# A change to a kernel

A Trainium2 kernel in raw Bass. Each change is traced through the code before it is run; then its result is given, and at the end why.

## The inputs

From the reference program:

~~~python
kernel_name = 'mk_gnn_resnorm_d4_gnn_r64_8779f1'
~~~

The reference program's inputs, by name, type and shape:

~~~text
x: float32 [50000, 256]
src: int32 [25000]
dst: int32 [25000]
edge_attr_3: float32 [25000, 3]
L0_gnn_W1: float32 [512, 512]
L0_gnn_b1: float32 [512]
L0_gnn_W2: float32 [512, 256]
L0_gnn_b2: float32 [256]
L1_gnn_W: float32 [256, 256]
L1_gnn_a_src: float32 [8, 32]
L1_gnn_a_dst: float32 [8, 32]
L1_gnn_edge_W: float32 [256, 3]
L1_gnn_edge_b: float32 [256]
L1_gnn_bias: float32 [256]
L2_gnn_Wv: float32 [256, 256]
L2_gnn_bv: float32 [256]
L2_gnn_wq: float32 [256]
L2_gnn_bq: float32 []
L2_gnn_wk: float32 [256]
L2_gnn_bk: float32 []
L3_gnn_W_conv: float32 [256, 128]
L3_gnn_b_conv: float32 [128]
L3_gnn_W_lin: float32 [128, 256]
L3_gnn_b_lin: float32 [256]
~~~

## The kernel

This version passes the check below. Parts that the changes do not touch are left out, as marked.

~~~python
from collections import namedtuple
from contextlib import ExitStack
import concourse.bass as bass
from concourse import mybir
F32 = mybir.dt.float32
F32R = mybir.dt.float32r
BF16 = mybir.dt.bfloat16
I32 = mybir.dt.int32
ALU = mybir.AluOpType
ACT = mybir.ActivationFunctionType
AX = mybir.AxisListType
P = 128
NODES = 50000
EDGES = 25000
FEAT = 256
HIDDEN = 512
# ... lines 17 to 21 left out
HC = HIDDEN // P
UNROLL = 4
TILES = -(-EDGES // (P * UNROLL)) * UNROLL
# ... lines 25 to 27 left out
MAP_COLS = -(-NODES // P)
PLAIN_COLS = NODES // P
TAIL = NODES - PLAIN_COLS * P
BATCH = 15
PIECE = 5
NOWHERE = 1 << 20
LOW = -1.0e30
EPS = 1e-5
Tile = namedtuple("Tile", "t slot pair turn")
ScanSpace = namedtuple("ScanSpace", "total between carry")
class Memory:
    pass
def tile_at(g, u, lag, unroll=UNROLL, tiles=TILES):
    t = g * unroll + (u - lag)
# ... lines 42 to 50 stand in the diff
        with eng.Fori(peeled, bodies) as g:
            for u in range(unroll):
                step(g, u)
    for u in range(lag):
        step(bodies + u // unroll, u % unroll)
def wait(eng, sem, value):
    if not (isinstance(value, int) and value <= 0):
        eng.wait_ge(sem, value)
def hold(eng, sem, value):
    if not (isinstance(value, int) and value <= 0):
        eng.wait_ge(sem, value)
        eng.nop(nofuse=True)
def col(ap, t, n=1):
    return ap[:, t:t + n] if isinstance(t, int) else ap[:, bass.ds(t, n)]
def tile_rows(ap, t):
    return ap[t * P:(t + 1) * P, :] if isinstance(t, int) else ap[bass.ds(t * P, P), :]
class Chain:
    def __init__(self, eng, sem, base=0):
        self.eng, self.sem, self.base, self.n = eng, sem, base, 0
    def __call__(self, ins):
        self.n += 1
        ins.then_inc(self.sem, 1)
        self.eng.wait_ge(self.sem, self.base + self.n)
# ... lines 74 to 86 left out
def build(nc, d, out):
    ctx = ExitStack()
    with ctx:
        def sb(name, shape, dt=F32):
            return ctx.enter_context(nc.sbuf_tensor(name, shape, dt))
        def dram(name, shape, dt=F32):
            return nc.dram_tensor(name, shape, dt).ap()
        bank = [ctx.enter_context(nc.psum_tensor(f"bank{i}", [P, 512], F32)) for i in range(8)]
# ... lines 95 to 139 left out
def weights(nc, d, m, sb):
    m.w1, m.w2 = sb("w1", [P, 2, 2 * FC, HIDDEN], F32R), sb("w2", [P, 2, HC, FEAT], F32R)
# ... lines 142 to 149 left out
    rows = ("b2", "bias", "bv", "bl", "q_row", "k_row")
    m.b2, m.bias, m.bv, m.res_bias, m.q_row, m.k_row = (sb(n + "_all", [P, FEAT]) for n in rows)
# ... lines 152 to 155 left out
    with (ctx, nc.Block() as block):
# ... lines 157 to 160 left out
        w1, w2 = tmp("w1", [P, 2 * FC, HIDDEN]), tmp("w2", [P, HC, FEAT])
# ... lines 162 to 166 left out
        stats = tmp("bias_stats", [P, 6])
# ... lines 168 to 171 left out
        loads = [
# ... lines 173 to 176 left out
            (m.bias[:], d.L1_bias.partition_broadcast(P)),
# ... lines 178 to 184 left out
        def _(sp):
            with nc.allow_non_contiguous_dma("columns of small vectors"):
                for to, frm in loads:
                    sp.dma_start(to, frm).then_inc(s.load_done, 16)
            sp.wait_ge(s.parts_done, 1)
            sp.dma_start(m.b1_parts[:], b1_split[:].rearrange("o k n -> o (k n)")).then_inc(s.parts_in, 16)
            for to, parts in ((m.res_parts, res_split), (m.bias_parts, bias_split), (m.bv_parts, bv_split)):
                sp.dma_start(to[:], parts[:].rearrange("o k n -> o (k n)")).then_inc(s.parts_in, 16)
# ... lines 193 to 220 left out
        def _(dve):
            link = Chain(dve, s.dve_chain)
            def split(row, parts, n):
                link(dve.tensor_copy(parts[:, 0, :], row))
                link(dve.tensor_tensor(rest[:, 0:n], row, parts[:, 0, :], ALU.subtract))
                link(dve.tensor_copy(parts[:, 1, :], rest[:, 0:n]))
                link(dve.tensor_tensor(rest[:, 0:n], rest[:, 0:n], parts[:, 1, :], ALU.subtract))
                return dve.tensor_copy(parts[:, 2, :], rest[:, 0:n])
            dve.wait_ge(s.load_done, 16 * len(loads))
            link(dve.tensor_tensor(w1[:, 0:FC, :], w1[:, 0:FC, :], w1[:, FC:2 * FC, :], ALU.subtract))
            dve.tensor_copy(m.w1[:, 0], w1[:])
            link(dve.tensor_copy(m.w2[:, 0], w2[:]))
            dve.tensor_tensor(m.w1[:, 1], w1[:], m.w1[:, 0].bitcast(F32), ALU.subtract)
            dve.tensor_tensor(m.w2[:, 1], w2[:], m.w2[:, 0].bitcast(F32), ALU.subtract)
# ... lines 235 to 243 left out
            link(dve.bn_stats(stats[:], m.bias[:]))
            dve.nop(nofuse=True)
            link(dve.bn_aggr(m.bias_mv[:], stats[:]))
            dve.tensor_scalar(m.bias_var_eps[:], m.bias_mv[:, 1:2], EPS, None, ALU.add)
            link(split(b1_row[:], b1_split, HIDDEN))
            link(split(m.bias[0:1, :], bias_split, FEAT))
# ... lines 250 to 309 left out
def structure(nc, d, m, outer):
# ... lines 311 to 314 left out
    with ctx:
        def sb(name, shape, dt=F32):
            return ctx.enter_context(nc.sbuf_tensor(name, shape, dt))
# ... lines 318 to 330 left out
        with nc.Block() as block:
            @block.sync
            def _(sp):
                for to, frm, off in flat:
                    sp.dma_start(to[:], frm[off:off + EPAD].rearrange("(b r e) -> r b e", b=BLOCKS, e=P))\
# ... lines 336 to 354 left out
            def _(dve):
# ... lines 356 to 358 left out
                for to, frm in ((dst, dst_i), (prev, prev_i), (nxt, next_i), (src, src_i), (eid, id_i)):
                    ins = dve.tensor_copy(to[:], frm[:])
# ... lines 361 to 400 left out
            def _(pe):
# ... lines 402 to 405 left out
                        ins = pe.transpose(m.bank[2 + k // 2][0:HEADS, at:at + ROWS], opens[:, b, k, :],
                                           m.ident[0:ROWS, 0:ROWS])
                ins.then_inc(s.opens_ready, 1)
                scan_rows_pe(pe, m, s, w, 1, 0, False)
                scan_rows_pe(pe, m, s, w, 1, 1, True)
                pe.wait_ge(s.cols_ready, 1)
                for k, rows in enumerate(cols):
                    for b in range(BLOCKS):
                        at = (k % 2) * TILES + b * ROWS
                        ins = pe.transpose(m.bank[4 + k // 2][:, at:at + ROWS], rows[:, b, :],
                                           m.ident[0:ROWS, 0:ROWS])
                ins.then_inc(s.cols_done, 1)
def load_key(sp, m, s, key, k):
    hold(sp, s.sel_done, k.t - (UNROLL - 1))
# ... lines 420 to 448 stand in the diff
             "zero_done", "map_staged"] + NORM_SEMS
    rings = ["src_in", "dst_in", "key_in", "src_out", "state_out", "map_out"]
    ctx, s = phase(nc, "edge_mlp", names, rings)
    with ctx:
        def sb(name, shape, dt=F32):
            return ctx.enter_context(nc.sbuf_tensor("mlp_" + name, shape, dt))
        idx = sb("idx", [P, UNROLL, 2], I32)
        map_at, map_val = sb("map_at", [P, UNROLL], I32), sb("map_val", [P, UNROLL], I32)
        xs, xd = sb("xs", [P, UNROLL, FEAT]), sb("xd", [P, UNROLL, FEAT])
        key = sb("key", [P, UNROLL, P + 1])
        x_high, x_low = sb("x_high", [P, 2, 2 * FEAT], F32R), sb("x_low", [P, 2, 2 * FEAT], F32R)
        h_high, h_low = sb("h_high", [P, 2, HIDDEN], F32R), sb("h_low", [P, 2, HIDDEN], F32R)
        same, cont = sb("same", [P, UNROLL, P], F32R), sb("cont", [P, UNROLL, P])
        aggT = sb("aggT", [P, 2, HC, P])
        a_high, a_low = sb("a_high", [P, 2, HC, P], F32R), sb("a_low", [P, 2, HC, P], F32R)
        res, y, rows = sb("res", [P, UNROLL, FEAT]), sb("y", [P, UNROLL, FEAT]), sb("rows", [P, UNROLL, FEAT])
        v = norm_space(sb)
        p_tr, p_hid, p_agg, p_out = (m.bank[2 * i:2 * i + 2] for i in range(4))
        with nc.Block() as block:
            @block.gpsimd
            def _(pool):
# ... lines 470 to 493 left out
                                                bounds_check=NODES - 1, oob_is_err=False)\
                            .then_inc(s.map_out[k.slot], 16)
                    if k := tile_at(g, u, 1):
                        hold(pool, s.dst_in[k.slot], 16 * (k.turn + 1))
                        hold(pool, s.y_done, k.t - (UNROLL - 1))
                        pool.tensor_tensor(res[:, k.slot, :], xd[:, k.slot, :], m.b2[:], ALU.add).then_inc(s.res_done, 1)
                run_steps(pool, step, 1)
                for slot in range(UNROLL):
                    pool.wait_ge(s.map_out[slot], 16 * (TILES // UNROLL))
            @block.sync
            def _(sp):
                def step(g, u):
                    if k := tile_at(g, u, 0):
                        load_key(sp, m, s, key, k)
# ... lines 508 to 517 stand in the diff
            @block.tensor
            def _(pe):
                def products(out_ap, high, low, w, start):
                    for c in range(len(high)):
                        for j, (a, b) in enumerate(((high[c], w[:, 0, c, :]), (high[c], w[:, 1, c, :]), (low[c], w[:, 0, c, :]))):
                            ins = pe.matmul(out_ap, a, b, start=start and c == 0 and j == 0,
                                            stop=c == len(high) - 1 and j == 2)
                    return ins
                def step(g, u):
                    if k := tile_at(g, u, 0):
                        pe.wait_ge(s.src_in[k.slot], 16 * (k.turn + 1))
                        pe.wait_ge(s.dst_in[k.slot], 16 * (k.turn + 1))
                        wait(pe, s.low_done, k.t - 1)
                        for c in range(FC):
# ... lines 532 to 535 left out
                        ins.then_inc(s.tr_done, 1)
                    if k := tile_at(g, u, 1):
                        wait(pe, s.relu_low_done, k.t - 1)
                        pe.matmul(p_hid[k.pair][:], m.ones3[:], m.b1_parts[:], start=True, stop=False)
                        pe.wait_ge(s.low_done, k.t + 1)
                        cut = [slice(c * P, (c + 1) * P) for c in range(2 * FC)]
                        products(p_hid[k.pair][:], [x_high[:, k.pair, c] for c in cut], [x_low[:, k.pair, c] for c in cut],
                                 m.w1, False).then_inc(s.hid_done, 1)
                    if k := tile_at(g, u, 2):
                        pe.wait_ge(s.relu_low_done, k.t + 1)
                        pe.wait_ge(s.sel_done, k.t + 1)
                        wait(pe, s.carry_done, k.t - 1)
                        for c in range(HC):
                            for part in (h_high, h_low):
# ... lines 550 to 567 stand in the diff
                        act.copy(x_high[:, k.pair, :], p_tr[k.pair][:]).then_inc(s.high_done, 1)
                    if k := tile_at(g, u, 1):
# ... lines 570 to 594 stand in the diff
                        dve.scalar_tensor_tensor(y[:, k.slot, :], p_out[k.pair][:, 0:FEAT], col(m.rdeg, k.t),
                                                 res[:, k.slot, :], ALU.mult, ALU.add).then_inc(s.y_done, 1)
# ... lines 597 to 614 stand in the diff
    alpha, beta, gamma = out
    bm, bv = m.bias_mv[0:n, 0:1], m.bias_mv[0:n, 1:2]
    dve.wait_ge(s.aff_root, base + 1)
    link(dve.reciprocal(r1, root))
    link(dve.scalar_tensor_tensor(t, mean, bm, cov, ALU.mult, ALU.subtract))
    link(dve.tensor_tensor(t, t, r1, ALU.mult))
    link(dve.tensor_tensor(u, r1, r1, ALU.mult))
    link(dve.tensor_tensor(u, u, var, ALU.mult))
    link(dve.scalar_tensor_tensor(u, t, -2.0, u, ALU.mult, ALU.add))
    dve.tensor_scalar(cov, u, bv, None, ALU.add).then_inc(s.aff_ask, 1)
    link(dve.tensor_tensor(t, r1, mean, ALU.mult))
    link(dve.tensor_scalar(t, t, bm, -1.0, ALU.add, ALU.mult))
    dve.wait_ge(s.aff_root, base + 2)
    link(dve.reciprocal(beta, root))
# ... lines 629 to 633 left out
    link(dve.reciprocal(r3, root))
def affine_roots(act, s, m, n, base, var, cov, root):
    for k, v in enumerate((var, cov, cov)):
        act.wait_ge(s.aff_ask, base + k + 1)
        act.activation(root, v, ACT.Sqrt, bias=m.eps[0:n]).then_inc(s.aff_root, 1)
def untouched_nodes(nc, d, m, out, n, first, tiles, unroll, batch, piece):
    main = tiles > 1
    pieces, slots = unroll // piece, min(2 * piece, unroll)
    names = ["seen", "dve_chain", "aff_ask", "aff_root", "scalars_done", "scaled", "tr_done", "evac_done",
             "proj_done", "bn_done", "mv_done", "root_done", "recip_done", "rows_done", "bn2_done",
# ... lines 644 to 646 left out
    with ctx:
        tag = "main_" if main else "tail_"
        def sb(name, shape, dt=F32):
            return ctx.enter_context(nc.sbuf_tensor(tag + name, shape, dt))
        xin = sb("xin", [n, unroll, FEAT])
        stats, junk = sb("stats", [n, 2, 6]), sb("junk", [n, 2, FEAT])
# ... lines 653 to 656 left out
        ystats, mv = sb("ystats", [n, 2, 6]), sb("mv", [n, 2, 2])
        root, rstd, shift = sb("root", [n, 2, 1]), sb("rstd", [n, 2, 1]), sb("shift", [n, 2, 1])
# ... lines 659 to 661 left out
        x_at = d.x[first:first + n * tiles, :].rearrange("(p k) f -> p (k f)", p=n)
        out_at = out[first:first + n * tiles, :].rearrange("(p k) f -> p (k f)", p=n)
        def at(g, u, lag):
            return tile_at(g, u, lag, unroll, tiles)
        def steps(eng, step, lag):
            run_steps(eng, step, lag, unroll, tiles)
        def batch_of(g, u, lag):
            v = u - lag
            return g * (unroll // batch) + v // batch, v % unroll // batch, v % batch
# ... lines 671 to 674 left out
        with nc.Block() as block:
            @block.sync
            def _(sp):
                def step(g, u):
                    if (k := at(g, u, 0)) and u % piece == 0:
                        hold(sp, s.x3_done, k.t - unroll + piece)
# ... lines 681 to 683 left out
                    if (k := at(g, u, B + 3)) and v % piece == piece - 1:
                        slot = (v % slots) // piece
                        hold(sp, s.rows_done, k.t + 1)
# ... lines 687 to 691 left out
                stores = tiles // piece
# ... lines 693 to 695 left out
            def _(pool):
# ... lines 697 to 704 left out
                def put_away(t, slot, turn):
# ... lines 706 to 708 left out
                    to = m.idx_l1[:, t - 5:t - 4, 0] if isinstance(t, int) else m.idx_l1[:, bass.ds(t - 5, 1), 0]
                    pool.tensor_copy(to, pos[:, slot:slot + 1])
                def step(g, u):
                    if u % 2 == 1:
                        j = u // 2
                        look_up(g * (unroll // 2) + j, j % 5, g * (unroll // 10) + j // 5)
                if main:
                    steps(pool, step, 0)
                    done = tiles // 2
# ... lines 718 to 723 left out
            def _(act):
                def step(g, u):
# ... lines 726 to 728 left out
                    if k := at(g, u, B):
# ... lines 730 to 732 left out
                        act.activation(x3[:, k.pair, :], xin[:, k.slot, :], ACT.Identity,
                                       bias=aff[:, slot, 2, i:i + 1], scale=aff[:, slot, 0, i:i + 1])\
# ... lines 735 to 740 left out
                    if k := at(g, u, B + 2):
                        act.wait_ge(s.mv_done, k.t + 1)
                        wait(act, s.recip_done, k.t - 1)
                        act.activation(root[:, k.pair, :], mv[:, k.pair, 1:2], ACT.Sqrt, bias=m.eps[0:n])\
                           .then_inc(s.root_done, 1)
                    if k := at(g, u, B + 3):
                        v = u - (B + 3)
                        slot = v % slots
                        act.wait_ge(s.recip_done, k.t + 1)
                        if v % piece == 0:
                            wait(act, s.out_done[slot // piece], 16 * (k.t // (2 * piece)) if isinstance(k.t, int)
                                 else 16 * (g * (unroll // (2 * piece)) + v // (2 * piece)))
                        act.activation(yrows[:, slot, :], p_out[k.pair][0:n, 0:FEAT], ACT.Identity,
                                       bias=shift[:, k.pair, :], scale=rstd[:, k.pair, :]).then_inc(s.rows_done, 1)
                steps(act, step, B + 3)
            @block.tensor
            def _(pe):
                def step(g, u):
# ... lines 759 to 765 left out
                    if k := at(g, u, B + 2):
                        pe.wait_ge(s.evac_done, k.t + 1)
                        wait(pe, s.rows_done, k.t - 1)
# ... lines 769 to 775 left out
            def _(dve):
                def step(g, u):
                    if k := at(g, u, 0):
# ... lines 779 to 782 left out
                        dve.bn_stats(stats[:, k.pair, :], xin[:, k.slot, :]).then_inc(s.bn_done, 1)
                        dve.scalar_tensor_tensor(junk[:, k.pair, :], xin[:, k.slot, :], 1.0 / FEAT, m.bias[0:n], ALU.mult, ALU.mult,
                                                 accum_out=mom[:, slot, 2, i:i + 1])
                        hold(dve, s.bn_done, k.t + 1)
                        dve.bn_aggr(mom[:, slot, 0:2, i], stats[:, k.pair, :]).then_inc(s.seen, 1)
# ... lines 788 to 799 left out
                    if k := at(g, u, B):
                        _, slot, i = batch_of(g, u, B)
                        dve.wait_ge(s.scaled, k.t + 1)
                        dve.scalar_tensor_tensor(x3[:, k.pair, :], m.bias[0:n], aff[:, slot, 1, i:i + 1],
                                                 x3[:, k.pair, :], ALU.mult, ALU.add).then_inc(s.x3_done, 1)
                    if k := at(g, u, B + 2):
                        dve.wait_ge(s.proj_done, k.t + 1)
                        wait(dve, s.bn2_done, k.t - 1)
                        dve.bn_stats(ystats[:, k.pair, :], p_out[k.pair][0:n, 0:FEAT]).then_inc(s.bn2_done, 1)
                        wait(dve, s.root_done, k.t - 1)
                        hold(dve, s.bn2_done, k.t + 1)
                        dve.bn_aggr(mv[:, k.pair, :], ystats[:, k.pair, :]).then_inc(s.mv_done, 1)
                    if k := at(g, u, B + 3):
                        dve.wait_ge(s.root_done, k.t + 1)
                        wait(dve, s.rows_done, k.t - 1)
                        link = Chain(dve, s.norm_chain, k.t)
                        link(dve.reciprocal(rstd[:, k.pair, :], root[:, k.pair, :]))
                        dve.scalar_tensor_tensor(shift[:, k.pair, :], mv[:, k.pair, 0:1], -1.0, rstd[:, k.pair, :],
                                                 ALU.mult, ALU.mult).then_inc(s.recip_done, 1)
                steps(dve, step, B + 3)
def gather_pos(pool, m, s, k, to, table, idx, ready):
    pool.indirect_dma_start(to, None, table, bass.IndirectOffsetOnAxis(ap=idx, axis=0),
                            bounds_check=EPAD - 1, oob_is_err=False).then_inc(ready, 16)
def gat_scores(nc, d, m):
    names = ["idx_staged", "bn_done", "seen", "root_done", "recip_done", "scal_done", "put_done", "x1_done", "tr_done", "evac_done",
# ... lines 825 to 828 left out
    with ctx:
        def sb(name, shape, dt=F32):
            return ctx.enter_context(nc.sbuf_tensor("gs_" + name, shape, dt))
# ... lines 832 to 834 left out
        stats, mom, junk = sb("stats", [P, 2, 6]), sb("mom", [P, UNROLL, 3]), sb("junk", [P, 2, FEAT])
        root, rstd, scal = sb("root", [P, 2, 1]), sb("rstd", [P, 2, 1]), sb("scal", [P, UNROLL, 2])
# ... lines 837 to 841 left out
        with nc.Block() as block:
            @block.sync
            def _(sp):
# ... lines 845 to 858 left out
                run_steps(sp, step, 4)
# ... lines 860 to 862 left out
            def _(pool):
# ... lines 864 to 876 left out
                run_steps(pool, step, 0)
            @block.scalar
            def _(act):
                def step(g, u):
                    if k := tile_at(g, u, 1):
                        act.wait_ge(s.seen, k.t + 1)
                        wait(act, s.recip_done, k.t - 1)
                        act.activation(root[:, k.pair, :], mom[:, k.slot, 1:2], ACT.Sqrt, bias=m.eps[:]).then_inc(s.root_done, 1)
                    if k := tile_at(g, u, 2):
                        act.wait_ge(s.scal_done, k.t + 1)
                        wait(act, s.tr_done, k.t - 1)
                        act.activation(x1[:, k.pair, :], xs[:, k.slot, :], ACT.Identity, bias=scal[:, k.slot, 1:2],
                                       scale=scal[:, k.slot, 0:1]).then_inc(s.x1_done, 1)
# ... lines 890 to 899 left out
                run_steps(act, step, 4)
                affine_roots(act, s, m, P, 0, m.row_stat[:, 1, :], m.row_stat[:, 2, :], root_all[:])
            @block.tensor
            def _(pe):
                def step(g, u):
# ... lines 905 to 914 left out
                    if k := tile_at(g, u, 4):
# ... lines 916 to 925 left out
                        for i, (rows, wgt) in enumerate(linear):
                            pe.matmul(p_lin[k.pair][:, 0:HEADS], rows, wgt, start=i == 0, stop=i == len(linear) - 1)
# ... lines 928 to 931 left out
                run_steps(pe, step, 4)
            @block.vector
            def _(dve):
# ... lines 935 to 938 left out
                def step(g, u):
                    if k := tile_at(g, u, 1):
# ... lines 941 to 943 left out
                        dve.bn_stats(stats[:, k.pair, :], xs[:, k.slot, :]).then_inc(s.bn_done, 1)
                        dve.scalar_tensor_tensor(junk[:, k.pair, :], xs[:, k.slot, :], 1.0 / FEAT, m.bias[:], ALU.mult, ALU.mult,
                                                 accum_out=mom[:, k.slot, 2:3])
                        hold(dve, s.bn_done, k.t + 1)
                        dve.bn_aggr(mom[:, k.slot, 0:2], stats[:, k.pair, :]).then_inc(s.seen, 1)
                    if k := tile_at(g, u, 2):
                        dve.wait_ge(s.root_done, k.t + 1)
                        wait(dve, s.x1_done, k.t - (UNROLL - 1))
                        dve.reciprocal(rstd[:, k.pair, :], root[:, k.pair, :]).then_inc(s.recip_done, 1)
                        dve.wait_ge(s.recip_done, k.t + 1)
                        dve.scalar_tensor_tensor(scal[:, k.slot, 0:1], rstd[:, k.pair, :], col(m.untouched, k.t),
                                                 col(m.touched, k.t), ALU.mult, ALU.add)
                        dve.scalar_tensor_tensor(scal[:, k.slot, 1:2], mom[:, k.slot, 0:1], rstd[:, k.pair, :],
                                                 col(neg_un, k.t), ALU.mult, ALU.mult).then_inc(s.scal_done, 1)
                        to = m.row_stat[:, :, k.t] if isinstance(k.t, int) else \
                            m.row_stat[:, :, bass.ds(k.t, 1)].rearrange("p k o -> p (k o)")
                        dve.tensor_copy(to, mom[:, k.slot, :]).then_inc(s.put_done, 1)
                    if k := tile_at(g, u, 4):
# ... lines 962 to 970 left out
                        to = m.score[:, k.t, :] if isinstance(k.t, int) else \
                            m.score[:, bass.ds(k.t, 1), :].rearrange("p o h -> p (o h)")
                        dve.tensor_tensor(to, red[:, k.pair, :], p_lin[k.pair][:, 0:HEADS], ALU.add)\
                           .then_inc(s.score_done, 1)
                run_steps(dve, step, 4)
# ... lines 976 to 989 left out
def softmax_rows(dve, link, act_exp, m, s, w, score, run, spread, heads, n):
    scan_rows(dve, link, m, s, w, score, run, heads, n, "max")
    scan_rows(dve, link, m, s, w, run, spread, heads, n + 1, "back")
    link(dve.tensor_tensor(score, score, spread, ALU.subtract))
# ... lines 994 to 999 left out
        def sb(name, shape, dt=F32):
            return ctx.enter_context(nc.sbuf_tensor("sm_" + name, shape, dt))
# ... lines 1002 to 1049 left out
        def sb(name, shape, dt=F32):
            return ctx.enter_context(nc.sbuf_tensor("sq_" + name, shape, dt))
# ... lines 1052 to 1094 left out
def select(dve, m, s, key, same, cont, k, weight=None):
    dve.wait_ge(s.key_in[k.slot], 16 * (k.turn + 1))
    wait(dve, s.agg_done, k.t - (UNROLL - 1))
    dve.tensor_scalar(cont[:, k.slot, :], key[:, k.slot, 1:P + 1], key[:, k.slot, 0:1], None, ALU.is_equal)
    if weight is None:
        ins = dve.tensor_scalar(same[:, k.slot, :], key[:, k.slot, 1:P + 1], col(m.dst, k.t), None, ALU.is_equal)
    else:
        ins = dve.tensor_scalar(same[:, k.slot, :], key[:, k.slot, 1:P + 1], col(m.dst, k.t), col(weight, k.t),
                                ALU.is_equal, ALU.mult)
    ins.then_inc(s.sel_done, 1)
def carry_over(dve, s, aggT, cont, p_agg, k, chunks, user_done):
    dve.wait_ge(s.agg_done, k.t + 1)
    wait(dve, user_done, k.t - 1)
    dve.wait_ge(s.sel_done, k.t + 1)
    wait(dve, s.carry_done, k.t)
    for c in range(chunks):
        ins = dve.scalar_tensor_tensor(aggT[:, k.pair, c, :], cont[:, k.slot, :], aggT[:, 1 - k.pair, c, P - 1:P],
                                       p_agg[k.pair][:, c * P:(c + 1) * P], ALU.mult, ALU.add)
    ins.then_inc(s.carry_done, 1)
def gat_sum(nc, d, m):
    names = ["sel_done", "weigh_done", "agg_done", "carry_done", "y_done", "zero_done", "k_done"] + NORM_SEMS
    ctx, s = phase(nc, "gat_sum", names, ["key_in", "h_in", "own_in", "state_out"])
    with ctx:
        def sb(name, shape, dt=F32):
            return ctx.enter_context(nc.sbuf_tensor("gc_" + name, shape, dt))
        key, same, cont = sb("key", [P, UNROLL, P + 1]), sb("same", [P, UNROLL, P]), sb("cont", [P, UNROLL, P])
        h, own, msg = sb("h", [P, UNROLL, FEAT]), sb("own", [P, UNROLL, FEAT]), sb("msg", [P, 2, FEAT])
        aggT, junk, rows = sb("aggT", [P, 2, FC, P]), sb("junk", [P, 2, FEAT]), sb("rows", [P, UNROLL, FEAT])
        v = norm_space(sb)
        p_agg, p_y = m.bank[0:2], m.bank[2:2 + UNROLL]
        with nc.Block() as block:
            @block.sync
            def _(sp):
                def step(g, u):
                    if k := tile_at(g, u, 0):
                        load_key(sp, m, s, key, k)
                        hold(sp, s.weigh_done, k.t - (UNROLL - 1))
                        sp.dma_start(h[:, k.slot, :], tile_rows(m.h_src, k.t)).then_inc(s.h_in[k.slot], 16)
                    if k := tile_at(g, u, 2):
                        hold(sp, s.y_done, k.t - (UNROLL - 1))
                        sp.dma_start(own[:, k.slot, :], tile_rows(m.state[1], k.t)).then_inc(s.own_in[k.slot], 16)
                    if k := tile_at(g, u, 8):
                        hold(sp, s.rows_done, k.t + 1)
                        sp.dma_start(tile_rows(m.state[2], k.t), rows[:, k.slot, :]).then_inc(s.state_out[k.slot], 16)
                run_steps(sp, step, 8)
                for slot in range(UNROLL):
                    sp.wait_ge(s.state_out[slot], 16 * (TILES // UNROLL))
            @block.scalar
            def _(act):
                def step(g, u):
                    if k := tile_at(g, u, 6):
                        norm_root(act, m, s, v, k)
# ... lines 1147 to 1153 stand in the diff
                def step(g, u):
                    if k := tile_at(g, u, 4):
                        wait(pe, s.rows_done, k.t - (UNROLL - 1))
                        pe.matmul(p_y[k.slot][:, 0:FEAT], m.ones3[:], m.bias_parts[:], start=True, stop=False)
                        pe.wait_ge(s.own_in[k.slot], 16 * (k.turn + 1))
                        pe.matmul(p_y[k.slot][:, 0:FEAT], m.ident[:], own[:, k.slot, :], start=False, stop=False)
                        pe.wait_ge(s.carry_done, k.t + 1)
                        for c in range(FC):
                            ins = pe.matmul(p_y[k.slot][:, c * P:(c + 1) * P], aggT[:, k.pair, c, :], m.ident[:],
                                            start=False, stop=c == FC - 1)
                        ins.then_inc(s.y_done, 1)
                    if k := tile_at(g, u, 2):
                        pe.wait_ge(s.weigh_done, k.t + 1)
                        pe.wait_ge(s.sel_done, k.t + 1)
                        wait(pe, s.carry_done, k.t - 1)
                        for c in range(FC):
                            ins = pe.matmul(p_agg[k.pair][:, c * P:(c + 1) * P], msg[:, k.pair, c * P:(c + 1) * P],
                                            same[:, k.slot, :], start=True, stop=True)
                        ins.then_inc(s.agg_done, 1)
                run_steps(pe, step, 4)
            @block.vector
            def _(dve):
                dve.memset(aggT[:, 1, :, P - 1], 0.0).then_inc(s.zero_done, 1)
                dve.wait_ge(s.zero_done, 1)
                def step(g, u):
                    if k := tile_at(g, u, 8):
                        wait(dve, s.k_done, k.t - 1)
                        dve.wait_ge(s.rows_done, k.t + 1)
                        dve.scalar_tensor_tensor(junk[:, k.pair, :], rows[:, k.slot, :], 1.0, m.k_row[:], ALU.mult, ALU.mult,
                                                 accum_out=col(m.k_dst, k.t)).then_inc(s.k_done, 1)
                    if k := tile_at(g, u, 3):
                        carry_over(dve, s, aggT, cont, p_agg, k, FC, s.y_done)
                    if k := tile_at(g, u, 5):
                        dve.wait_ge(s.y_done, k.t + 1)
                        norm_stats(dve, s, v, p_y[k.slot][:, 0:FEAT], k)
                    if k := tile_at(g, u, 1):
                        select(dve, m, s, key, same, cont, k)
# ... lines 1191 to 1198 left out
                    if k := tile_at(g, u, 6):
                        norm_shift(dve, s, v, k)
                run_steps(dve, step, 8)
# ... lines 1202 to 1211 left out
def scalar_scores(nc, d, m):
    ctx, s = phase(nc, "scalar_scores", ["idx_staged", "scaled", "x2_done", "q_done"], ["x_in", "src_in", "x2_out"])
    with ctx:
        def sb(name, shape, dt=F32):
            return ctx.enter_context(nc.sbuf_tensor("ss_" + name, shape, dt))
# ... lines 1217 to 1219 left out
        with nc.Block() as block:
            @block.sync
            def _(sp):
# ... lines 1223 to 1228 left out
                run_steps(sp, step, 5)
# ... lines 1230 to 1232 left out
            def _(pool):
# ... lines 1234 to 1236 left out
                run_steps(pool, step, 0)
            @block.scalar
            def _(act):
                def step(g, u):
                    if k := tile_at(g, u, 3):
                        act.wait_ge(s.src_in[k.slot], 16 * (k.turn + 1))
                        wait(act, s.x2_done, k.t - 1)
                        act.activation(ax[:, k.pair, :], xs[:, k.slot, :], ACT.Identity, bias=col(gamma, k.t),
                                       scale=col(alpha, k.t)).then_inc(s.scaled, 1)
                run_steps(act, step, 3)
            @block.vector
            def _(dve):
                def step(g, u):
                    if k := tile_at(g, u, 4):
                        wait(dve, s.x2_out[k.slot], 16 * k.turn)
                        dve.wait_ge(s.scaled, k.t + 1)
                        dve.scalar_tensor_tensor(x2[:, k.slot, :], m.bias[:], col(beta, k.t), ax[:, k.pair, :],
# ... lines 1254 to 1258 left out
                run_steps(dve, step, 4)
def scalar_sum(nc, d, m):
    names = ["sel_done", "agg_done", "carry_done", "y_done", "zero_done", "scaled", "res_done"] + NORM_SEMS
    ctx, s = phase(nc, "scalar_sum", names, ["key_in", "x_in", "own_in", "state_out", "res_out"])
    with ctx:
        def sb(name, shape, dt=F32):
            return ctx.enter_context(nc.sbuf_tensor("sc_" + name, shape, dt))
        key, same, cont = sb("key", [P, UNROLL, P + 1]), sb("same", [P, UNROLL, P]), sb("cont", [P, UNROLL, P])
        xs, own = sb("xs", [P, UNROLL, FEAT]), sb("own", [P, UNROLL, FEAT])
        aggT, rows = sb("aggT", [P, 2, FC, P]), sb("rows", [P, UNROLL, FEAT])
        z, res = sb("z", [P, UNROLL, FEAT]), sb("res", [P, UNROLL, FEAT])
        v = norm_space(sb)
        p_agg, p_y = m.bank[0:2], m.bank[2:2 + UNROLL]
        with nc.Block() as block:
            @block.sync
            def _(sp):
                def step(g, u):
                    if k := tile_at(g, u, 0):
                        load_key(sp, m, s, key, k)
# ... lines 1278 to 1287 left out
                run_steps(sp, step, 9)
# ... lines 1289 to 1292 left out
            def _(pool):
                def step(g, u):
                    if k := tile_at(g, u, 8):
                        hold(pool, s.rows_done, k.t + 1)
                        hold(pool, s.res_out[k.slot], 16 * k.turn)
                        pool.tensor_tensor(res[:, k.slot, :], rows[:, k.slot, :], m.res_bias[:], ALU.add).then_inc(s.res_done, 1)
                run_steps(pool, step, 8)
            @block.scalar
            def _(act):
                def step(g, u):
                    if k := tile_at(g, u, 6):
                        norm_root(act, m, s, v, k)
                    if k := tile_at(g, u, 8):
                        wait(act, s.state_out[k.slot], 16 * k.turn)
                        act.wait_ge(s.rows_done, k.t + 1)
                        act.activation(z[:, k.slot, :], rows[:, k.slot, :], ACT.Copy, scale=col(m.dinv, k.t)).then_inc(s.scaled, 1)
# ... lines 1309 to 1315 stand in the diff
                def step(g, u):
                    if k := tile_at(g, u, 4):
                        wait(pe, s.rows_done, k.t - (UNROLL - 1))
                        pe.matmul(p_y[k.slot][:, 0:FEAT], m.ones3[:], m.bv_parts[:], start=True, stop=False)
                        pe.wait_ge(s.own_in[k.slot], 16 * (k.turn + 1))
                        pe.matmul(p_y[k.slot][:, 0:FEAT], m.ident[:], own[:, k.slot, :], start=False, stop=False)
                        pe.wait_ge(s.carry_done, k.t + 1)
                        for c in range(FC):
                            ins = pe.matmul(p_y[k.slot][:, 0:FEAT], aggT[:, k.pair, c, :], m.wv[:, c, :],
                                            start=False, stop=c == FC - 1)
                        ins.then_inc(s.y_done, 1)
                    if k := tile_at(g, u, 2):
                        pe.wait_ge(s.x_in[k.slot], 16 * (k.turn + 1))
                        pe.wait_ge(s.sel_done, k.t + 1)
                        wait(pe, s.carry_done, k.t - 1)
                        for c in range(FC):
                            ins = pe.matmul(p_agg[k.pair][:, c * P:(c + 1) * P], xs[:, k.slot, c * P:(c + 1) * P],
                                            same[:, k.slot, :], start=True, stop=True)
                        ins.then_inc(s.agg_done, 1)
                run_steps(pe, step, 4)
            @block.vector
            def _(dve):
                dve.memset(aggT[:, 1, :, P - 1], 0.0).then_inc(s.zero_done, 1)
                dve.wait_ge(s.zero_done, 1)
                def step(g, u):
                    if k := tile_at(g, u, 3):
                        carry_over(dve, s, aggT, cont, p_agg, k, FC, s.y_done)
                    if k := tile_at(g, u, 5):
                        dve.wait_ge(s.y_done, k.t + 1)
                        norm_stats(dve, s, v, p_y[k.slot][:, 0:FEAT], k)
                    if k := tile_at(g, u, 1):
                        select(dve, m, s, key, same, cont, k, m.attn2)
                    if k := tile_at(g, u, 6):
                        norm_shift(dve, s, v, k)
                run_steps(dve, step, 6)
def gcn(nc, d, m, out):
# ... lines 1352 to 1354 left out
    with ctx:
        def sb(name, shape, dt=F32):
            return ctx.enter_context(nc.sbuf_tensor("gn_" + name, shape, dt))
        idx, out_idx = sb("idx", [P, UNROLL], I32), sb("out_idx", [P, UNROLL], I32)
        key, same, cont = sb("key", [P, UNROLL, P + 1]), sb("same", [P, UNROLL, P]), sb("cont", [P, UNROLL, P])
        xs, own, res = sb("xs", [P, UNROLL, FEAT]), sb("own", [P, UNROLL, FEAT]), sb("res", [P, UNROLL, FEAT])
        ax, x3 = sb("ax", [P, 2, FEAT]), sb("x3", [P, 2, FEAT])
        aggT, totT = sb("aggT", [P, 2, FC, P]), sb("totT", [P, 2, FC, P])
        y, rows = sb("y", [P, UNROLL, FEAT]), sb("rows", [P, UNROLL, FEAT])
        v = norm_space(sb)
        p_agg, p_out = m.bank[0:2], m.bank[2:4]
        alpha, beta, gamma = (m.affine[:, 1, j, :] for j in range(3))
        with nc.Block() as block:
            @block.sync
            def _(sp):
                def step(g, u):
                    if k := tile_at(g, u, 0):
                        load_sources(sp, m, s, xs, s.scaled, k)
                    if k := tile_at(g, u, 2):
                        load_key(sp, m, s, key, k)
# ... lines 1375 to 1379 left out
                run_steps(sp, step, 5)
            @block.gpsimd
            def _(pool):
                def step(g, u):
                    if k := tile_at(g, u, 0):
                        overlay(pool, m, s, xs, idx, m.state[3], k)
                    if k := tile_at(g, u, 12):
# ... lines 1387 to 1389 left out
                        hold(pool, s.rows_done, k.t + 1)
                        pool.indirect_dma_start(out, bass.IndirectOffsetOnAxis(ap=out_idx[:, k.slot:k.slot + 1], axis=0),
                                                rows[:, k.slot, :], None, bounds_check=NODES - 1, oob_is_err=False)\
                            .then_inc(s.out_done[k.slot], 16)
                run_steps(pool, step, 12)
                for slot in range(UNROLL):
                    pool.wait_ge(s.out_done[slot], 16 * (TILES // UNROLL))
            @block.scalar
            def _(act):
                def step(g, u):
                    if k := tile_at(g, u, 10):
                        norm_root(act, m, s, v, k)
                    if k := tile_at(g, u, 3):
                        act.wait_ge(s.src_in[k.slot], 16 * (k.turn + 1))
                        wait(act, s.x3_done, k.t - 1)
                        act.activation(ax[:, k.pair, :], xs[:, k.slot, :], ACT.Identity, bias=col(gamma, k.t),
# ... lines 1406 to 1412 stand in the diff
                def step(g, u):
                    if k := tile_at(g, u, 7):
                        pe.wait_ge(s.total_done, k.t + 1)
                        wait(pe, s.y_done, k.t - 1)
                        for c in range(FC):
                            ins = pe.matmul(p_out[k.pair][:, 0:FEAT], totT[:, k.pair, c, :], m.w_gcn[:, c, :],
                                            start=c == 0, stop=c == FC - 1)
                        ins.then_inc(s.proj_done, 1)
                    if k := tile_at(g, u, 5):
                        pe.wait_ge(s.own_in[k.slot], 16 * (k.turn + 1))
                        wait(pe, s.total_done, k.t - 1)
                        for c in range(FC):
                            pe.transpose(p_agg[k.pair][:, FEAT + c * P:FEAT + (c + 1) * P],
                                         own[:, k.slot, c * P:(c + 1) * P], m.ident[:])
                        pe.wait_ge(s.x3_done, k.t + 1)
                        pe.wait_ge(s.sel_done, k.t + 1)
                        for c in range(FC):
                            ins = pe.matmul(p_agg[k.pair][:, c * P:(c + 1) * P], x3[:, k.pair, c * P:(c + 1) * P],
                                            same[:, k.slot, :], start=True, stop=True)
                        ins.then_inc(s.agg_done, 1)
                run_steps(pe, step, 7)
            @block.vector
            def _(dve):
                dve.memset(aggT[:, 1, :, P - 1], 0.0).then_inc(s.zero_done, 1)
                dve.wait_ge(s.zero_done, 1)
                def step(g, u):
                    if k := tile_at(g, u, 8):
                        dve.wait_ge(s.proj_done, k.t + 1)
                        dve.wait_ge(s.res_in[k.slot], 16 * (k.turn + 1))
                        wait(dve, s.rows_done, k.t - (UNROLL - 1))
                        dve.scalar_tensor_tensor(y[:, k.slot, :], p_out[k.pair][:, 0:FEAT], col(m.dinv, k.t),
                                                 res[:, k.slot, :], ALU.mult, ALU.add).then_inc(s.y_done, 1)
                    if k := tile_at(g, u, 6):
                        carry_over(dve, s, aggT, cont, p_agg, k, FC, s.total_done)
# ... lines 1447 to 1449 left out
                    if k := tile_at(g, u, 6):
                        dve.wait_ge(s.carry_done, k.t + 1)
                        wait(dve, s.proj_done, k.t - 1)
                        dve.tensor_tensor(totT[:, k.pair, :, :], aggT[:, k.pair, :, :],
                                          p_agg[k.pair][:, FEAT:2 * FEAT].rearrange("p (c n) -> p c n", c=FC), ALU.add)\
                           .then_inc(s.total_done, 1)
                    if k := tile_at(g, u, 4):
                        select(dve, m, s, key, same, cont, k)
                        dve.wait_ge(s.scaled, k.t + 1)
                        wait(dve, s.agg_done, k.t - 1)
                        dve.scalar_tensor_tensor(x3[:, k.pair, :], m.bias[:], col(beta, k.t), ax[:, k.pair, :],
                                                 ALU.mult, ALU.add).then_inc(s.x3_done, 1)
                    if k := tile_at(g, u, 10):
                        norm_shift(dve, s, v, k)
                run_steps(dve, step, 10)
# ... lines 1465 to 1501 left out
~~~

## The check

Each version is built for the chip and then run in the instruction-level simulator with its race detector on. The run must end, and the outputs must be finite and agree with the reference within bounds. A version can fail by a data race, a semaphore race, a deadlock, NaN or inf, wrong values, a read of memory that it has not written, or a refusal by the build. The simulator fills memory that was never written with NaN and refuses most reads of bytes that still belong to an earlier tile.

## Change 1, to the kernel above

~~~diff
--- before.py
+++ after.py
@@ -42,9 +42,9 @@
     if isinstance(g, int) and not 0 <= t < tiles:
         return None
     return Tile(t, (u - lag) % unroll, (u - lag) % unroll % 2, g + (u - lag) // unroll)
-def run_steps(eng, step, lag, unroll=UNROLL, tiles=TILES):
+def run_steps(eng, step, lag, unroll=UNROLL, tiles=TILES, peeled=None):
     bodies = tiles // unroll
-    peeled = min(bodies, -(-(lag + UNROLL) // unroll))
+    peeled = min(bodies, peeled or 1 + -(-lag // unroll))
     for j in range(peeled * unroll):
         step(j // unroll, j % unroll)
     if bodies > peeled:
@@ -420,29 +420,28 @@
     frm = m.dst_f[k.t * P:k.t * P + P + 1] if isinstance(k.t, int) else m.dst_f[bass.ds(k.t * P, P + 1)]
     sp.dma_start(key[:, k.slot, :], frm.partition_broadcast(P)).then_inc(s.key_in[k.slot], 16)
 NORM_SEMS = ["bn_done", "mv_done", "root_done", "recip_done", "shift_done", "rows_done"]
-NormSpace = namedtuple("NormSpace", "stats mv root rstd shift")
-def norm_space(sb, n=P):
-    return NormSpace(sb("ystats", [n, UNROLL, 6]), sb("mv", [n, UNROLL, 2]), sb("root", [n, UNROLL, 1]),
-                     sb("rstd", [n, UNROLL, 1]), sb("shift", [n, UNROLL, 1]))
+NormSpace = namedtuple("NormSpace", "ring stats mv root rstd shift")
+def norm_space(sb, n=P, ring=UNROLL):
+    return NormSpace(ring, sb("ystats", [n, ring, 6]), sb("mv", [n, ring, 2]), sb("root", [n, ring, 1]),
+                     sb("rstd", [n, ring, 1]), sb("shift", [n, ring, 1]))
 def norm_stats(dve, s, v, y, k):
     dve.bn_stats(v.stats[:, k.slot, :], y).then_inc(s.bn_done, 1)
     hold(dve, s.bn_done, k.t + 1)
     dve.bn_aggr(v.mv[:, k.slot, :], v.stats[:, k.slot, :]).then_inc(s.mv_done, 1)
 def norm_root(act, m, s, v, k, n=P):
-    wait(act, s.recip_done, k.t - (UNROLL - 1))
+    wait(act, s.recip_done, k.t - (v.ring - 1))
     act.wait_ge(s.mv_done, k.t + 1)
     act.activation(v.root[:, k.slot, :], v.mv[:, k.slot, 1:2], ACT.Sqrt, bias=m.eps[0:n]).then_inc(s.root_done, 1)
 def norm_shift(dve, s, v, k):
-    wait(dve, s.rows_done, k.t - (UNROLL - 1))
+    wait(dve, s.rows_done, k.t - (v.ring - 1))
     dve.wait_ge(s.root_done, k.t + 1)
     dve.reciprocal(v.rstd[:, k.slot, :], v.root[:, k.slot, :]).then_inc(s.recip_done, 1)
     dve.wait_ge(s.recip_done, k.t + 1)
     dve.scalar_tensor_tensor(v.shift[:, k.slot, :], v.mv[:, k.slot, 0:1], -1.0, v.rstd[:, k.slot, :],
                              ALU.mult, ALU.mult).then_inc(s.shift_done, 1)
-def norm_rows(act, s, v, rows, y, k):
+def norm_rows(act, s, v, to, y, k):
     act.wait_ge(s.shift_done, k.t + 1)
-    act.activation(rows[:, k.slot, :], y, ACT.Identity, bias=v.shift[:, k.slot, :], scale=v.rstd[:, k.slot, :])\
-       .then_inc(s.rows_done, 1)
+    act.activation(to, y, ACT.Identity, bias=v.shift[:, k.slot, :], scale=v.rstd[:, k.slot, :]).then_inc(s.rows_done, 1)
 def edge_mlp(nc, d, m):
     names = ["idx_staged", "tr_done", "high_done", "low_done", "hid_done", "relu_done", "relu_low_done", "sel_done",
              "agg_done", "carry_done", "agg_high_done", "agg_low_done", "proj_done", "res_done", "y_done",
@@ -508,10 +507,10 @@
                     if k := tile_at(g, u, 1):
                         hold(sp, s.src_in[k.slot], 16 * (k.turn + 1))
                         sp.dma_start(tile_rows(m.x_src, k.t), xs[:, k.slot, :]).then_inc(s.src_out[k.slot], 16)
-                    if k := tile_at(g, u, 6):
+                    if k := tile_at(g, u, 7):
                         hold(sp, s.rows_done, k.t + 1)
                         sp.dma_start(tile_rows(m.state[1], k.t), rows[:, k.slot, :]).then_inc(s.state_out[k.slot], 16)
-                run_steps(sp, step, 6)
+                run_steps(sp, step, 7)
                 for slot in range(UNROLL):
                     sp.wait_ge(s.src_out[slot], 16 * (TILES // UNROLL))
                     sp.wait_ge(s.state_out[slot], 16 * (TILES // UNROLL))
@@ -550,18 +549,18 @@
                                 ins = pe.matmul(p_agg[k.pair][:, c * P:(c + 1) * P], part[:, k.pair, c * P:(c + 1) * P],
                                                 same[:, k.slot, :], start=part is h_high, stop=part is h_low)
                         ins.then_inc(s.agg_done, 1)
-                    if k := tile_at(g, u, 3):
+                    if k := tile_at(g, u, 4):
                         pe.wait_ge(s.agg_low_done, k.t + 1)
                         wait(pe, s.y_done, k.t - 1)
                         products(p_out[k.pair][:, 0:FEAT], [a_high[:, k.pair, c, :] for c in range(HC)],
                                  [a_low[:, k.pair, c, :] for c in range(HC)], m.w2, True).then_inc(s.proj_done, 1)
-                run_steps(pe, step, 3)
+                run_steps(pe, step, 4)
             @block.scalar
             def _(act):
                 def step(g, u):
-                    if k := tile_at(g, u, 5):
+                    if k := tile_at(g, u, 6):
                         wait(act, s.state_out[k.slot], 16 * k.turn)
-                        norm_rows(act, s, v, rows, y[:, k.slot, :], k)
+                        norm_rows(act, s, v, rows[:, k.slot, :], y[:, k.slot, :], k)
                     if k := tile_at(g, u, 0):
                         act.wait_ge(s.tr_done, k.t + 1)
                         wait(act, s.hid_done, k.t - 1)
@@ -570,25 +569,36 @@
                         act.wait_ge(s.hid_done, k.t + 1)
                         wait(act, s.agg_done, k.t - 1)
                         act.activation(h_high[:, k.pair, :], p_hid[k.pair][:], ACT.Relu).then_inc(s.relu_done, 1)
-                    if k := tile_at(g, u, 2):
+                    if k := tile_at(g, u, 3):
                         act.wait_ge(s.carry_done, k.t + 1)
                         wait(act, s.proj_done, k.t - 1)
                         act.copy(a_high[:, k.pair, :, :], aggT[:, k.pair, :, :]).then_inc(s.agg_high_done, 1)
-                    if k := tile_at(g, u, 4):
+                    if k := tile_at(g, u, 5):
                         norm_root(act, m, s, v, k)
-                run_steps(act, step, 5)
+                run_steps(act, step, 6)
             @block.vector
             def _(dve):
                 dve.memset(aggT[:, 1, :, P - 1], 0.0).then_inc(s.zero_done, 1)
                 dve.wait_ge(s.zero_done, 1)
                 def step(g, u):
-                    if k := tile_at(g, u, 1):
-                        select(dve, m, s, key, same, cont, k)
+                    if k := tile_at(g, u, 4):
+                        dve.wait_ge(s.agg_high_done, k.t + 1)
+                        dve.tensor_tensor(a_low[:, k.pair, :, :], aggT[:, k.pair, :, :],
+                                          a_high[:, k.pair, :, :].bitcast(F32), ALU.subtract).then_inc(s.agg_low_done, 1)
+                    if k := tile_at(g, u, 2):
+                        dve.wait_ge(s.relu_done, k.t + 1)
+                        dve.scalar_tensor_tensor(h_low[:, k.pair, :], p_hid[k.pair][:], 0.0,
+                                                 h_high[:, k.pair, :].bitcast(F32), ALU.max, ALU.subtract)\
+                           .then_inc(s.relu_low_done, 1)
                     if k := tile_at(g, u, 0):
                         dve.wait_ge(s.high_done, k.t + 1)
                         dve.tensor_tensor(x_low[:, k.pair, :], p_tr[k.pair][:], x_high[:, k.pair, :].bitcast(F32),
                                           ALU.subtract).then_inc(s.low_done, 1)
-                    if k := tile_at(g, u, 4):
+                    if k := tile_at(g, u, 3):
+                        carry_over(dve, s, aggT, cont, p_agg, k, HC, s.agg_low_done)
+                    if k := tile_at(g, u, 6):
+                        norm_shift(dve, s, v, k)
+                    if k := tile_at(g, u, 5):
                         dve.wait_ge(s.proj_done, k.t + 1)
                         dve.wait_ge(s.res_done, k.t + 1)
                         wait(dve, s.rows_done, k.t - (UNROLL - 1))
@@ -597,18 +607,8 @@
                         dve.wait_ge(s.y_done, k.t + 1)
                         norm_stats(dve, s, v, y[:, k.slot, :], k)
                     if k := tile_at(g, u, 1):
-                        dve.wait_ge(s.relu_done, k.t + 1)
-                        dve.scalar_tensor_tensor(h_low[:, k.pair, :], p_hid[k.pair][:], 0.0,
-                                                 h_high[:, k.pair, :].bitcast(F32), ALU.max, ALU.subtract)\
-                           .then_inc(s.relu_low_done, 1)
-                    if k := tile_at(g, u, 2):
-                        carry_over(dve, s, aggT, cont, p_agg, k, HC, s.agg_low_done)
-                        dve.wait_ge(s.agg_high_done, k.t + 1)
-                        dve.tensor_tensor(a_low[:, k.pair, :, :], aggT[:, k.pair, :, :],
-                                          a_high[:, k.pair, :, :].bitcast(F32), ALU.subtract).then_inc(s.agg_low_done, 1)
-                    if k := tile_at(g, u, 4):
-                        norm_shift(dve, s, v, k)
-                run_steps(dve, step, 4)
+                        select(dve, m, s, key, same, cont, k)
+                run_steps(dve, step, 6)
 AFFINE_LINKS = 13
 def affine_scalars(dve, link, s, m, n, base, mean, var, cov, root, out, tmp):
     r1, r3, t, u = tmp
@@ -1147,7 +1147,7 @@
                     if k := tile_at(g, u, 7):
                         wait(act, s.state_out[k.slot], 16 * k.turn)
                         wait(act, s.k_done, k.t - (UNROLL - 1))
-                        norm_rows(act, s, v, rows, p_y[k.slot][:, 0:FEAT], k)
+                        norm_rows(act, s, v, rows[:, k.slot, :], p_y[k.slot][:, 0:FEAT], k)
                 run_steps(act, step, 7)
             @block.tensor
             def _(pe):
@@ -1309,7 +1309,7 @@
                     if k := tile_at(g, u, 7):
                         wait(act, s.res_done, k.t - (UNROLL - 1))
                         wait(act, s.scaled, k.t - (UNROLL - 1))
-                        norm_rows(act, s, v, rows, p_y[k.slot][:, 0:FEAT], k)
+                        norm_rows(act, s, v, rows[:, k.slot, :], p_y[k.slot][:, 0:FEAT], k)
                 run_steps(act, step, 8)
             @block.tensor
             def _(pe):
@@ -1406,7 +1406,7 @@
                                        scale=col(alpha, k.t)).then_inc(s.scaled, 1)
                     if k := tile_at(g, u, 11):
                         wait(act, s.out_done[k.slot], 16 * k.turn)
-                        norm_rows(act, s, v, rows, y[:, k.slot, :], k)
+                        norm_rows(act, s, v, rows[:, k.slot, :], y[:, k.slot, :], k)
                 run_steps(act, step, 11)
             @block.tensor
             def _(pe):
~~~

### Trace

1. The hunks in order.
- `run_steps`: a `peeled` parameter is added, and the default count becomes `1 + -(-lag // unroll)`. It affects every pipeline.
- `NormSpace`/`norm_space`: a `ring` field, default `UNROLL`. `norm_root` and `norm_shift` wait on `recip_done`/`rows_done` at `k.t - (v.ring - 1)`. `norm_rows` takes its destination slice directly.
- `edge_mlp` sync: the store of `rows` moves from lag 6 to 7.
- `edge_mlp` tensor: the projection into `p_out` moves from lag 3 to 4.
- `edge_mlp` scalar: `norm_rows` 5 to 6, the `a_high` copy 2 to 3, `norm_root` 4 to 5.
- `edge_mlp` vector: `a_low` to lag 4 (it was in the lag 2 block), `h_low` 1 to 2, `carry_over` 2 to 3, `norm_shift` 4 to 6, `y` plus `norm_stats` 4 to 5. `select` stays at lag 1 but goes last. The new order is 4, 2, 0, 3, 6, 5, 1.
- `gat_sum`, `scalar_sum`, `gcn`: the `norm_rows` calls pass `rows[:, k.slot, :]`.

2. `run_steps`. The expression parses as `min(bodies, peeled or (1 + ceil(lag/unroll)))`. For unroll 4 the old value is ceil((lag+4)/4) = 1 + ceil(lag/4), which is the same: lag 6 gives 3, lag 8 gives 3, lag 11 gives 4. The first symbolic tile is at least 4*peeled - lag >= 4, so `k.t - 3` is at least 1. For a larger unroll with `untouched_nodes`' lag, more bodies may be peeled. The printed output wait agrees in its two forms: with t = g*unroll + v, and unroll a multiple of `2 * piece`, `k.t // (2 * piece)` equals the symbolic expression. The exact unroll passed is in omitted lines. With one tile, `min` gives 1. Nothing breaks in the printed lines.

3. Norm helpers. With `ring` = 4, `v.ring - 1` = 3 as before. All four `norm_rows` callers pass the slice that the old body formed, so the bytes are the same. `NormSpace(ring, ...)` matches the field order. This closes.

4. Buffer reuse in `edge_mlp`, at iteration T = 4g + u.
- `h_low` for T-2 overwrites the pair of T-4. Its `relu_done` >= T-1 comes from the `h_high` activation, which waited `agg_done` >= t-1 with t = T-2, so the aggregation of T-4 is complete.
- `p_hid` for t is restarted only after `relu_low_done` >= t-1, so `h_low` of t-2 has read the bank.
- `a_high` for t waits `proj_done` >= t-1, so the projection of t-2 is done with both `a_high` and `a_low` of that pair; `a_low` follows through `agg_high_done`.
- `carry_over` for t waits `agg_low_done` >= t-1. `a_low` of t-2 is issued one vector iteration earlier, and it had itself waited for the copy that reads `aggT`.
- `cont` of slot t%4 is rewritten by `select` for t+4 at vector iteration t+5. `carry_over` of t ran at t+3, and that of t+1, at t+4, waited `carry_done` >= t+1. Ordered.

No race is found in the moved accesses.

5. Progress between tensor and vector. Tensor iteration T, lag 1, needs `low_done` >= T, from vector iteration T-1. Its lag 2 needs `relu_low_done` >= T-1, which is `h_low` of T-2 in vector iteration T. That precedes lag 0 there and needs `relu_done` >= T-1 from scalar iteration T-1. `sel_done` >= T-1 comes from the last block of vector iteration T-1. `carry_over` of T-3 needs the aggregation of T-3, from tensor iteration T-1. The projection of T-4 needs `a_low` of T-4, first in vector iteration T, whose `a_high` is from scalar iteration T-1. Its `y_done` >= T-5 comes from vector iteration T-1. These do not cycle.

6. Progress between scalar and vector. Does the new `norm_rows` still find its shift made in time? The scalar step begins:
`if k := tile_at(g, u, 6):` ... `norm_rows(...)`, whose first line is `act.wait_ge(s.shift_done, k.t + 1)`. Only after it comes `if k := tile_at(g, u, 0):`, ending in `act.copy(x_high...).then_inc(s.high_done, 1)`.
The vector step has `if k := tile_at(g, u, 0): dve.wait_ge(s.high_done, k.t + 1)`, then lag 3, then `if k := tile_at(g, u, 6): norm_shift(...)`.
Both the shift and its user are now at lag 6 in the same iteration.

7. By hand. Scalar T = 0 to 5: `tile_at(..., 6)` gives t = -6 to -1, so None; `x_high` of 0 to 5 is written and `high_done` can reach 6. Vector T = 0 to 5: `norm_shift` is None throughout, so `shift_done` stays 0. At T = 5 vector computes `y` and the statistics of tile 0 (lag 5), so `mv_done` = 1. Scalar T = 5, lag 5, then does `norm_root` of tile 0: `root_done` = 1.
T = 6 (g = 1, u = 2): scalar takes lag 6 with t = 0. `wait(act, s.state_out[0], 0)` emits nothing. `norm_rows` waits `shift_done` >= 1, now 0.
Vector T = 6: `a_low` of tile 2 needs `agg_high_done` >= 3, given at scalar T = 5. `h_low` of tile 4 needs `relu_done` >= 5, given at scalar T = 5. Then lag 0, t = 6: `high_done` >= 7, now 6. The seventh increment is the `x_high` copy of tile 6, behind the blocked `norm_rows`. The increment of `shift_done` is behind the blocked `x_low`.

8. Can anything else raise either semaphore, or one instruction pass the other? `shift_done` is raised in `norm_shift` and `high_done` at the `x_high` copy, each only there in the printed lines. A wait holds its engine's own instruction stream, and the Trainium skill's TensorE page states that ScalarE and VectorE queues are strict FIFO. T = 6 lies in the peeled bodies (3 bodies, T = 0 to 11), so the loop form plays no part. The old code had `norm_rows` at lag 5 against `norm_shift` at lag 4, so the shift came from vector iteration T-1. `gat_sum` (7 against 6) and `gcn` (11 against 10) keep that gap of one. The cycle is real.

9. Remaining places. The sync store at lag 7 waits `rows_done` >= t+1 and would follow `norm_rows` at lag 6. The gpsimd waits on `y_done` for `res` are at t-3 and need only older tiles. Neither feeds `shift_done` or releases the cycle.

10. Weighing. The buffer hand-overs in step 4 hold, and the peeling and the norm helpers are harmless in the printed lines. The circular wait at iteration 6 of `edge_mlp` occurs on every schedule: scalar waits for the shift of tile 0 and vector waits for `x_high` of tile 6. The forecast is that the run stops there.

Verdict before the run: it deadlocks (chance of passing: 2 in 100).

### Result

The version deadlocked.

~~~text
DeadlockException: Deadlock detected!
simulate(): machine quiescent with 7 timeline(s) still parked — deadlock:
  Core 0: DVE waits for ACT, ACT waits for DVE.
  The program has branches, so an instruction said to be still to come may never run.
  Core 0: DVE is stuck at I-2008 (TensorTensor, kernel.py:595): edge_mlp_high_done (Sem102) is 6 and must be >= 7. ACT I-1705 (TensorCopy, kernel.py:567) would add 1, but comes 2 instructions after I-1702, where ACT is stuck; 9 more instructions would add to it.
  Core 0: ACT is stuck at I-1702 (Activation, kernel.py:444): edge_mlp_shift_done (Sem121) is 0 and must be >= 1. DVE I-2020 (TensorScalarPtr, kernel.py:440) would add 1, but comes 8 instructions after I-2008, where DVE is stuck; 15 more instructions would add to it.
  Core 0: PE is stuck at I-1306 (EventSemaphore, just before kernel.py:531): edge_mlp_src_in3 (Sem126) is 16 and must be >= 32. PL I-595 (DMACopy, kernel.py:479) would add 16, but comes 9 instructions after I-580, where PL is stuck; 1 more instruction would add to it.
  Core 0: PL is stuck at I-580 (EventSemaphore, just before kernel.py:498): edge_mlp_y_done (Sem114) is 1 and must be >= 2. DVE I-2023 (TensorScalarPtr, kernel.py:605) would add 1, but comes 10 instructions after I-2008, where DVE is stuck; 14 more instructions would add to it.
  Core 0: SP is stuck at I-875 (EventSemaphore, just before kernel.py:512): edge_mlp_rows_done (Sem122) is 0 and must be >= 1. ACT I-1702 (Activation, kernel.py:444) would add 1, but ACT is stuck at it; 15 more instructions would add to it.
~~~

## Trying a fix

Steps 6 and 7 found this circle: DVE at line 595 has edge_mlp_high_done 6 and needs 7, ACT at line 444 has edge_mlp_shift_done 0 and needs 1. The repair makes the shift before that x_low wait; PE, PL and SP are stuck behind the pair.

~~~diff
--- before.py
+++ after.py
@@ -591,4 +591,6 @@
                                                  h_high[:, k.pair, :].bitcast(F32), ALU.max, ALU.subtract)\
                            .then_inc(s.relu_low_done, 1)
+                    if k := tile_at(g, u, 6):
+                        norm_shift(dve, s, v, k)
                     if k := tile_at(g, u, 0):
                         dve.wait_ge(s.high_done, k.t + 1)
@@ -597,6 +599,4 @@
                     if k := tile_at(g, u, 3):
                         carry_over(dve, s, aggT, cont, p_agg, k, HC, s.agg_low_done)
-                    if k := tile_at(g, u, 6):
-                        norm_shift(dve, s, v, k)
                     if k := tile_at(g, u, 5):
                         dve.wait_ge(s.proj_done, k.t + 1)
~~~

At iteration T every wait before and inside the moved norm_shift needs scalar work of T-1 or older, so norm_rows is released and high_done follows. All lags stay. The shift and mv slots remain guarded by rows_done at a distance of four tiles, so the move opens no race. The remaining risk is a second fault hidden behind this stop, in edge_mlp or in the longer peeling of untouched_nodes; it looks small. Chance of passing: 90 in 100.

The patched version passed the check.

The pass confirms that the shift now comes ahead of the wait for `high_done` and shows no second fault that the check can find; the patched version was not run on a chip. The patch cures the fault and keeps every lag of the change. It gives up the place of `norm_shift` after `carry_over`. The gap of one iteration between shift and `norm_rows` is not restored. No run tested the peeling or the norm helpers alone.

## Why change 1 failed

The rule, from code and message: a wait blocks the later increments of its own engine, so two engines stop when each one's increment stands behind its wait for the other. Before the change `norm_rows` was at lag 5 and `norm_shift` at lag 4, so the shift came from the vector iteration before. A chip would hang too: the Trainium skill's page on debugging hangs lists unsatisfiable semaphore waits as a cause of hangs.

The trace in hindsight. The forecast was right. Steps 6 and 7 decided it: equal lags, with each engine's increment behind its own wait. The result bears out step 8's claim that the cycle is real, and the pass of the patched version agrees with step 9 that the sync and gpsimd waits are not its root. That pass also agrees with steps 4 and 5, that the other moved hand-overs neither race nor cycle in the simulator. Step 2 left the unroll of `untouched_nodes` open because its call is in left-out lines; the patched version keeps the new peeling.

To carry over. When the lags of a software pipeline are shifted or its blocks reordered across engines, compare for each wait the producer's lag and its place in the step. With equal lags, check whether the producer stands behind a wait for something that the waiting engine issues later in the same step. Such a circle can also run over several steps, as when the producer has the larger lag, or through a third engine.
